# A change to a kernel

A Trainium2 kernel in raw Bass. Each change is traced through the code before it is run; then its result is given, and at the end why.

## The inputs

From the reference program:

~~~python
kernel_name = 'mk_gnn_resnorm_d4_gnn_r32_a93b61'
~~~

The reference program's inputs, by name, type and shape:

~~~text
x: float32 [3125, 256]
src: int32 [50000]
dst: int32 [50000]
edge_attr_50: float32 [50000, 50]
edge_type_2: int32 [50000]
edge_weight: float32 [50000]
L1_gnn_query: float32 [64, 256]
L1_gnn_gate_w1: float32 [512, 256]
L1_gnn_gate_b1: float32 [256]
L1_gnn_gate_w2: float32 [256, 256]
L1_gnn_gate_b2: float32 [256]
L1_gnn_W1: float32 [2, 768, 512]
L1_gnn_q1: float32 [512, 4]
L1_gnn_k1: float32 [512, 4]
L1_gnn_b1: float32 [512]
L1_gnn_W2: float32 [2, 512, 512]
L1_gnn_q2: float32 [512, 4]
L1_gnn_k2: float32 [512, 4]
L1_gnn_b2: float32 [512]
L1_gnn_W3: float32 [2, 512, 128]
L1_gnn_q3: float32 [128, 1]
L1_gnn_k3: float32 [128, 1]
L1_gnn_b3: float32 [128]
L1_gnn_proj_w: float32 [128, 256]
L1_gnn_proj_b: float32 [256]
L2_gnn_aw_W: float32 [256, 256]
L2_gnn_aw_b: float32 [256]
L2_gnn_m1_W: float32 [50, 256]
L2_gnn_m1_b: float32 [256]
L2_gnn_m2_W: float32 [256, 256]
L2_gnn_m2_b: float32 [256]
L2_gnn_o1_W: float32 [256, 256]
L2_gnn_o1_b: float32 [256]
L2_gnn_o2_W: float32 [256, 256]
L2_gnn_o2_b: float32 [256]
L3_gnn_W: float32 [256, 256]
L3_gnn_b: float32 [256]
~~~

## The kernel

This version passes the check below. Parts that the changes do not touch are left out, as marked.

~~~python
from contextlib import ExitStack
import numpy as np
import concourse.bass as bass
from concourse import mybir
F32 = mybir.dt.float32
I32 = mybir.dt.int32
ALU = mybir.AluOpType
ACT = mybir.ActivationFunctionType
AX = mybir.AxisListType
N, E, D = 3125, 50000, 256
P = 125
NT, ET = N // P, E // P
EC = 100
NEC = ET // EC
K = 64
R = 2 * K
CP, CA = 112, 7
NCH = CP * CA
G = 4
NG = NCH // G
STAGES = NG + 2
NCOL = (STAGES + 2) * G
LV = 6
# ... lines 24 to 27 left out
def host_constants():
    t = np.arange(R) % K
    masks = np.zeros((128, LV + 1, G, 128), np.float32)
    for lv in range(LV):
        b = t // (1 << lv)
        masks[:, lv] = ((b[:, None] + 1 == b[None, :]) & (b[None, :] % 2 == 1))[:, None, :]
    ident = np.eye(128, dtype=np.float32)
    masks[:, LV] = ident[:, None, :]
# ... lines 36 to 38 left out
    return dict(c_masks=masks, c_ident=ident, c_iota=np.ascontiguousarray(iota), c_column=column, c_tri=tri,
                c_low=np.ascontiguousarray(tri.T))
class Mem:
    def __init__(self, nc, phase):
        self.nc, self.phase, self.ctx, self.sems = nc, phase, ExitStack(), []
# ... lines 44 to 52 left out
    def ps(self, name, shape=(128, 512)):
        return self.ctx.enter_context(self.nc.psum_tensor(f"{self.phase}_{name}_ps", list(shape), F32))
# ... lines 55 to 57 left out
def layer0_order(nc, mem, dr, turns):
    raw = {n: mem.sb("r_" + n, [EC, NEC, P], I32) for n in ("src", "dst")}
    f = {n: mem.sb("f_" + n, [EC, NEC, P]) for n in ("src", "dst")}
    th = mem.sb("th", [EC, NEC, P])
    ident, tri, ones = mem.sb("ident", [128, 128]), mem.sb("tri", [128, 128]), mem.sb("ones", [128, 128])
# ... lines 63 to 65 left out
    one, through, row = mem.sb("one", [P, ET]), mem.sb("through", [P, ET]), mem.sb("row", [P, ET], I32)
    need = mem.sb("need", [1, 1])
    S8 = 8
    at, out = mem.sb("at", [P, 2, S8], I32), mem.sb("out", [P, 2, S8, 3])
    pst = [mem.ps(f"t{q}") for q in range(2)]
    before, tiles_sum = mem.ps("before"), mem.ps("tiles")
    landed, floats, turned, copied, touched, counted, placed, listed, nopped = (mem.sem(n) for n in (
        "landed", "floats", "turned", "copied", "touched", "counted", "placed", "listed", "nopped"))
    moved = [mem.sem(f"moved{q}") for q in range(2)]
    vec = nc.vector
    def tiles(name):
        return dr[name].rearrange("(c p l) -> p c l", p=EC, l=P)
    with nc.Block() as block:
        @block.sync
        def _(sp):
            for t, name in ((raw["src"], "src"), (raw["dst"], "dst"), (th, "edge_weight")):
                sp.dma_start(t[:], tiles(name)).then_inc(landed, 16)
            for t, name in ((ident, "c_ident"), (tri, "c_tri"), (column, "c_column"), (iota, "c_iota")):
                sp.dma_start(t[:], dr[name]).then_inc(landed, 16)
        @block.tensor
        def _(pe):
            pe.wait_ge(landed, 16 * 7)
            pe.wait_ge(floats, 1)
            for n in range(3 * NEC):
                field = (f["src"], f["dst"], th)[n // NEC]
                if n >= 2:
                    pe.wait_ge(copied, n - 1)
                nc.tensor.transpose(pst[n % 2][0:P, 0:EC], field[:, n % NEC, :], ident[0:EC, 0:EC]).then_inc(turned, 1)
# ... lines 94 to 97 left out
        def _(dve):
# ... lines 99 to 101 left out
            for n in ("src", "dst"):
# ... lines 103 to 122 left out
            vec.tensor_scalar(need[:], through[0:1, ET - 1:ET], 1.0 / (2 * G * K),
                              (3 * G * K - 1) / (2 * G * K) - 0.5 + 1 / 1024, ALU.mult, ALU.add)
            dve.drain()
            vec.tensor_tensor(others[:], number[:], place[:], ALU.subtract)
            vec.tensor_scalar(need[:], need[:], ROUND, None, ALU.add)
            dve.drain()
            vec.tensor_scalar(others[:], others[:], through[:, ET - 1:ET], None, ALU.add)
            vec.tensor_scalar(need[:], need[:], -ROUND, None, ALU.add)
            dve.drain()
            vec.tensor_copy(turns[:], need[:])
# ... lines 133 to 163 left out
def layer0_prepare(nc, mem, dr, col):
# ... lines 165 to 169 left out
    pk = mem.sb("pk", [CP, 4, CA, R])
    rh = mem.sb("rh", [CP, CA, R])
    ident = mem.sb("ident0", [128, 128])
    pst = [mem.ps(f"t0{q}", [128, 4, 128]) for q in range(2)]
    blank, landed, angles, sines = mem.sem("blank"), mem.sem("landed"), mem.sem("angles"), mem.sem("sines")
    packed, stored, turned, copied = mem.sem("packed"), mem.sem("stored"), mem.sem("turned"), mem.sem("copied")
    full, rest = CP - 1, E - (CP - 1) * W
    vec = nc.vector
    def steps(t):
        return t[:].rearrange("p (a k) -> p a k", k=K)
    with nc.Block() as block:
        @block.sync
        def _(sp):
# ... lines 183 to 187 left out
            sp.dma_start(ident[:], dr["c_ident"]).then_inc(landed, 16)
# ... lines 189 to 192 left out
            sp.dma_start(dr["rho"][NCH:NCOL, :], fi[0:NCOL - NCH, 0:R]).then_inc(stored, 16)
            sp.wait_ge(stored, 32)
        @block.vector
        def _(dve):
# ... lines 197 to 202 left out
            vec.tensor_scalar(k1[:], th[:], 1 / (2 * np.pi), ROUND, ALU.mult, ALU.add)
            vec.tensor_scalar(k2[:], th[:], 1 / (2 * np.pi), 0.25, ALU.mult, ALU.add)
            dve.drain()
            vec.tensor_scalar(k2[:], k2[:], ROUND, None, ALU.add)
            vec.tensor_scalar(k1[:], k1[:], -ROUND, None, ALU.add)
            dve.drain()
            vec.tensor_scalar(k2[:], k2[:], -ROUND, None, ALU.add)
            vec.scalar_tensor_tensor(y1[:], k1[:], -TWO_PI_HI, th[:], ALU.mult, ALU.add)
            dve.drain()
            vec.scalar_tensor_tensor(y2[:], k2[:], -TWO_PI_HI, th[:], ALU.mult, ALU.add)
            vec.scalar_tensor_tensor(v1[:], k1[:], -TWO_PI_LO, y1[:], ALU.mult, ALU.add)
            dve.drain()
            vec.tensor_scalar(y2[:], y2[:], float(np.pi / 2), None, ALU.add)
            vec.tensor_scalar(y1[:], v1[:], PI_SAFE, -PI_SAFE, ALU.min, ALU.max)
            dve.drain()
            vec.scalar_tensor_tensor(v2[:], k2[:], -TWO_PI_LO, y2[:], ALU.mult, ALU.add)
            dve.drain()
            vec.tensor_scalar(y2[:], v2[:], PI_SAFE, -PI_SAFE, ALU.min, ALU.max).then_inc(angles, 1)
            vec.tensor_scalar(rh[:, :, 0:K], steps(fi), 255.0, None, ALU.min)
            vec.tensor_scalar(rh[:, :, K:R], steps(fj), 255.0, None, ALU.min).then_inc(packed, 1)
            dve.drain()
            vec.tensor_tensor(v1[:], fi[:], fj[:], ALU.not_equal)
            vec.tensor_scalar(v2[:], fj[:], 256.0, None, ALU.is_lt)
            dve.drain()
            vec.scalar_tensor_tensor(k1[:], fi[:], 256.0, v1[:], ALU.is_lt, ALU.mult)
            vec.scalar_tensor_tensor(k2[:], fj[:], 1.0, v2[:], ALU.add, ALU.mult)
            dve.drain()
            vec.scalar_tensor_tensor(v1[:], fi[:], 1.0, k1[:], ALU.add, ALU.mult)
            for side in range(2):
                vec.tensor_scalar(pk[:, 2, :, side * K:side * K + K], steps(k2), -1.0, None, ALU.add)
            dve.drain()
            for side in range(2):
                vec.tensor_scalar(pk[:, 0, :, side * K:side * K + K], steps(v1), -1.0, None, ALU.add)
            vec.memset(fi[:], 0.0)
            vec.memset(col[:, :, NCH:NCOL], -1.0)
            dve.drain()
            for kind in (1, 3):
                vec.memset(col[:, kind, NCH:NCOL], 0.0)
            dve.drain()
            dve.nop().then_inc(packed, 1)
            dve.wait_ge(sines, 2)
            vec.tensor_scalar(pk[:, 1, :, 0:K], steps(cs), -1.0, None, ALU.add)
            vec.tensor_scalar(pk[:, 1, :, K:R], steps(sn), -1.0, None, ALU.mult)
            vec.tensor_copy(pk[:, 3, :, 0:K], steps(sn))
            vec.tensor_scalar(pk[:, 3, :, K:R], steps(cs), -1.0, None, ALU.add)
            dve.drain()
            dve.nop().then_inc(packed, 1)
            for a in range(CA):
                dve.wait_ge(turned, a + 1)
                vec.tensor_copy(col[:, :, a:NCH:CA], pst[a % 2][:, :, 0:CP]).then_inc(copied, 1)
        @block.scalar
        def _(act):
            act.wait_ge(angles, 1)
            nc.scalar.activation(sn[:], y1[:], ACT.Sin).then_inc(sines, 1)
            nc.scalar.activation(cs[:], y2[:], ACT.Sin).then_inc(sines, 1)
        @block.tensor
        def _(pe):
            pe.wait_ge(packed, 3)
            pe.wait_ge(landed, 16 * 3)
            for a in range(CA):
                if a >= 2:
                    pe.wait_ge(copied, a - 1)
                for kind in range(4):
                    last = nc.tensor.transpose(pst[a % 2][:, kind, 0:CP], pk[:, kind, a, :], ident[0:CP, 0:CP])
                last.then_inc(turned, 1)
def layer0_turn(nc, mem, dr, col, turns, mt):
    masks = mem.sb("masks", [128, LV + 1, G, 128])
    ident = mem.sb("ident1", [128, 128])
    iota = mem.sb("iota1", [128, 512])
    column = mem.sb("column1", [128, 3])
    rb = [mem.sb(f"rb{q}", [128, G, R]) for q in range(2)]
    sc = mem.sb("sc", [128, 4, G])
    lta, ltb, lt = mem.sb("lta", [128, G, R]), mem.sb("ltb", [128, G, R]), mem.sb("lt", [128, G, R])
    wta, wtb = mem.sb("wta", [128, G, D]), mem.sb("wtb", [128, G, D])
    wt = [mem.sb(f"wt{q}", [128, G, D]) for q in range(2)]
    lm = [mem.sb(f"lm{q}", [128, LV, G, R]) for q in range(2)]
    st = [mem.sb(f"st{q}", [128, 2, G, R]) for q in range(2)]
    wx = [mem.sb(f"wx{q}", [128, G, D]) for q in range(2)]
    xt = [mem.sb(f"xt{q}", [128, G, R]) for q in range(2)]
# ... lines 282 to 295 stand in the diff
            sp.dma_start(masks[:], dr["c_masks"]).then_inc(sems["consts"], 16)
            sp.dma_start(ident[:], dr["c_ident"]).then_inc(sems["consts"], 16)
            sp.dma_start(iota[:], dr["c_iota"]).then_inc(sems["consts"], 16)
            sp.dma_start(column[:], dr["c_column"]).then_inc(sems["consts"], 16)
            def load(group, q):
                rows = dr["rho"].rearrange("c r -> (c r)")[bass.ds(group * (G * R), G * R)]
                sp.dma_start(rb[q][:].rearrange("p g r -> p (g r)"), rows.partition_broadcast(128)).then_inc(
                    (sems["rb_in0"], sems["rb_in1"])[q], 16)
            load(0, 0)
            load(1, 1)
            need = sp.value_load(turns[:], min_val=1, max_val=STAGES // 2)
            with sp.Fori(0, STAGES // 2) as i:
                with sp.If(i < need):
                    for u in range(2):
                        sp.wait_ge(sems["rb_free"], 2 * i + u + 1)
                        if u == 0:
                            load(2 * i + 2, 0)
                        else:
                            load(2 * i + 3, 1)
            sp.wait_ge(sems["rb_in0"], need * 16 + 16)
            sp.nop().then_inc(sems["all_in"], 1)
            sp.wait_ge(sems["rb_in1"], need * 16 + 16)
            sp.nop().then_inc(sems["all_in"], 1)
        @block.vector
        def _(dve):
            def build(group, q, landed, parts):
                if 0 in parts:
                    dve.wait_ge((sems["rb_in0"], sems["rb_in1"])[q], landed)
                    vec.tensor_copy(sc[:], col[:, :, bass.ds(group * G, G)])
                    dve.drain()
                    if not isinstance(group, int):
                        dve.wait_ge(sems["w_made"], group)
                for g in parts:
                    a = (sc[:, 0, g:g + 1], sc[:, 1, g:g + 1], ALU.is_equal, ALU.mult)
                    b = (sc[:, 2, g:g + 1], sc[:, 3, g:g + 1], ALU.is_equal, ALU.mult)
                    vec.tensor_scalar(lta[:, g, :], rb[q][:, g, :], *a)
                    vec.tensor_scalar(ltb[:, g, :], rb[q][:, g, :], *b)
                    vec.tensor_scalar(wta[:, g, :], iota[:, 0:D], *a)
                    last = vec.tensor_scalar(wtb[:, g, :], iota[:, 0:D], *b)
                if G - 1 in parts:
                    last.then_inc(sems["w_parts"], 1)
                    dve.drain()
                    if not isinstance(group, int):
                        dve.wait_ge(sems["lt_masked"], group)
                    vec.tensor_tensor(lt[:], lta[:], ltb[:], ALU.add).then_inc(sems["lt_made"], 1)
            def pick(q):
                vec.tensor_scalar(st[q][:, 0], rb[q][:], column[:, 0:1], None, ALU.is_equal)
                vec.tensor_scalar(st[q][:, 1], rb[q][:], column[:, 1:2], None, ALU.is_equal)
# ... lines 344 to 354 stand in the diff
                dve.wait_ge(sems["u_made"], k * G + c + 1)
                vec.tensor_tensor(m[:].rearrange("p h c -> p (h c)"), psu[:], m[:].rearrange("p h c -> p (h c)"),
                                  ALU.add).then_inc(sems["m_grown"], 1)
                dve.drain()
            dve.wait_ge(sems["consts"], 64)
            vec.memset(m[:], 0.0)
            for q in range(2):
                vec.memset(st[q][:], 0.0)
                vec.memset(wx[q][:], 0.0)
            dve.drain()
            for h in range(2):
                vec.tensor_copy(m[:, h, 128 * h:128 * h + 128], ident[:])
# ... lines 367 to 373 stand in the diff
                with dve.If(i < need):
# ... lines 375 to 395 stand in the diff
            def mask(j, q):
                pool.wait_ge(sems["lt_made"], j + 1)
                pool.wait_ge(sems["wx_made"], j if not isinstance(j, int) else 1)
                tt(lm[q][:, 0], lt[:], masks[:, 0], ALU.mult).then_inc(sems["levels"], 1)
                for lv in range(1, LV):
                    last = tt(lm[q][:, lv], lt[:], masks[:, lv], ALU.mult)
                last.then_inc(sems["lt_masked"], 1)
                pool.wait_ge(sems["levels"], j + 1)
                tt(xt[q][:], lm[q][:, 0], masks[:, LV], ALU.add).then_inc(sems["x_made"], 1)
                pool.wait_ge(sems["w_parts"], j + 1)
                tt(wt[q][:], wta[:], wtb[:], ALU.add).then_inc(sems["w_made"], 1)
            pool.wait_ge(sems["consts"], 64)
            pool.nop().then_inc(sems["wx_made"], 1)
            mask(0, 0)
            need = pool.value_load(turns[:], min_val=1, max_val=STAGES // 2)
            with pool.Fori(0, STAGES // 2) as i:
                with pool.If(i < need):
                    for u in range(2):
# ... lines 414 to 425 stand in the diff
            need = act.value_load(turns[:], min_val=1, max_val=STAGES // 2)
            with act.Fori(0, STAGES // 2) as i:
                with act.If(i < need):
                    for u in range(2):
                        k = 2 * i + u
                        copy_y(k, 0)
                        for lv in range(1, LV):
                            copy_y(k, lv)
                            if lv <= G:
                                copy_r(k, lv - 1)
                        act.wait_ge(sems["wx_made"], k + 2)
                        for h in range(2):
                            last = nc.scalar.copy(wx[u][:, 2 * h:2 * h + 2, :], psw[:, 2 * h:2 * h + 2, :])
                        last.then_inc(sems["wx_copied"], 1)
        @block.tensor
        def _(pe):
# ... lines 442 to 470 stand in the diff
                    pe.wait_ge(sems["st_made"], k + 1)
                for h in range(2):
                    last = mm(psr[:, 0:D], st[q][:, h, c, :], m[:, h, :], start=(h == 0), stop=(h == 1))
                last.then_inc(sems["r_made"], 1)
            def make_u(k, q, c):
                pe.wait_ge(sems["r_copied"], k * G + c + 1)
                if c == 0:
                    pe.wait_ge(sems["wx_copied"], k + 1)
                for h in range(2):
                    last = mm(psu[:, h * D:h * D + D], wx[q][:, c, 128 * h:128 * h + 128], rs[:], start=True, stop=True)
                last.then_inc(sems["u_made"], 1)
            pe.wait_ge(sems["consts"], 64)
            need = pe.value_load(turns[:], min_val=1, max_val=STAGES // 2)
            with pe.Fori(0, STAGES // 2) as i:
                with pe.If(i < need):
                    for u in range(2):
                        k = 2 * i + u
                        start_x(k, u)
                        for lv in range(1, LV):
                            make_y(k, u, lv)
                            if lv <= G:
                                make_r(k, 1 - u, lv - 1)
# ... lines 493 to 509 stand in the diff
HF = 4
Q4 = U // HF
KS = -(-(ET + NT - 1) // U) * U
NODE_SHIFT = 0.5 / P - 0.5
def edge_lists(mem):
    shape = [EC, NEC, P]
    k = {n: mem.sb("k_" + n, shape) for n in ("nf", "nb", "nfirst", "nlast")}
    k["member"] = mem.sb("k_member", [EC, NEC, KS])
    k["nk"] = mem.sb("k_nk", [1, KS], I32)
    k["etile"] = mem.sb("k_etile", [1, KS + U], I32)
    k["cut"] = mem.sb("k_cut", [P, KS])
    k["dloc"] = mem.sb("k_dloc", [P, KS + U])
    k["w"] = mem.sb("k_w", [P, KS + U, 4])
    for n in ("row_step", "src_step"):
        k[n] = mem.sb("k_" + n, [P, KS], I32)
    for n in ("row_tile", "drow_tile", "src_tile", "dst_tile"):
        k[n] = mem.sb("k_" + n, [P, ET], I32)
    k["ncont"] = mem.sb("k_ncont", [4, ET + 1])
    k["ntile"] = mem.sb("k_ntile", [4, 2, ET])
    return k
def edge_order(nc, mem, dr, keep):
    shape = [EC, NEC, P]
    ints = {n: mem.sb("i_" + n, shape, I32) for n in ("src", "dst", "edge_type_2")}
    f = {n: mem.sb("f_" + n, shape) for n in ints}
    ew, row, drow, d1, tmp, tmp2 = (mem.sb(n, shape) for n in ("ew", "row", "drow", "d1", "tmp", "tmp2"))
    cut, one = mem.sb("cut", shape), mem.sb("one", shape)
    lo, hi, cnt, start, end, gap = (mem.sb(n, [EC, NEC]) for n in ("lo", "hi", "cnt", "start", "end", "gap"))
    gapb, eid = mem.sb("gapb", shape), mem.sb("eid", shape)
    column = mem.sb("column", [128, 3])
    ident, tri, ones = mem.sb("ident2", [128, 128]), mem.sb("tri", [128, 128]), mem.sb("ones2", [128, 128])
    iota = mem.sb("iota2", [128, 512])
    at_or_past = mem.sb("atp", [EC, NEC, KS])
    nk, valid, steps = mem.sb("nk", [P, KS]), mem.sb("valid", [P, KS]), mem.sb("stepf", [P, KS])
    edges = mem.sb("edges", [4, 2, ET])
    cont, single, both = mem.sb("cont", [4, ET + 1]), mem.sb("single", [4, ET]), mem.sb("both", [4, 2, ET])
    ps_start, pst, pss = mem.ps("start"), [mem.ps(f"t2{q}") for q in range(2)], [mem.ps(f"s2{q}") for q in range(2)]
    landed, floats, counted, placed = (mem.sem("o_" + n) for n in ("landed", "floats", "counted", "placed"))
    stored, back, turned, copied = (mem.sem("o_" + n) for n in ("stored", "back", "turned", "copied"))
    member, summed, taken, cosine = (mem.sem("o_" + n) for n in ("member", "summed", "taken", "cosine"))
    vec = nc.vector
    def tiles(name):
        return dr[name].rearrange("(c p l) -> p c l", p=EC, l=P)
    with nc.Block() as block:
        @block.sync
        def _(sp):
            for n, t in list(ints.items()) + [("edge_weight", ew)]:
                sp.dma_start(t[:], tiles(n)).then_inc(landed, 16)
            sp.dma_start(ident[:], dr["c_ident"]).then_inc(landed, 16)
            sp.dma_start(tri[:], dr["c_tri"]).then_inc(landed, 16)
            sp.dma_start(iota[:], dr["c_iota"]).then_inc(landed, 16)
            sp.dma_start(column[:], dr["c_column"]).then_inc(landed, 16)
            sp.wait_ge(floats, 1)
            with nc.allow_non_contiguous_dma(reason="one word per edge tile"):
                sp.dma_start(dr["ends"][0].rearrange("(c p) -> p c", p=EC), f["dst"][:, :, 0]).then_inc(stored, 16)
                sp.dma_start(dr["ends"][1].rearrange("(c p) -> p c", p=EC), f["dst"][:, :, P - 1]).then_inc(stored, 16)
            sp.wait_ge(stored, 32)
            sp.dma_start(edges[:].rearrange("h s e -> h (s e)"),
                         dr["ends"].rearrange("s e -> (s e)").partition_broadcast(4)).then_inc(back, 16)
        @block.vector
        def _(dve):
            dve.wait_ge(landed, 16 * 8)
            vec.memset(keep["dloc"][:], -1.0)
            vec.memset(keep["w"][:], 0.0)
            for n in ints:
                vec.tensor_copy(f[n][:], ints[n][:])
            vec.memset(ones[:], 1.0)
            vec.memset(one[:], 1.0)
            vec.memset(keep["etile"][:], 0)
            dve.drain()
            dve.nop().then_inc(floats, 1)
            fd = f["dst"]
            vec.scalar_tensor_tensor(row[:], f["edge_type_2"][:], float(N), f["src"][:], ALU.mult, ALU.add)
            vec.scalar_tensor_tensor(drow[:], f["edge_type_2"][:], float(N), fd[:], ALU.mult, ALU.add)
            vec.tensor_scalar(d1[:], fd[:], 1.0, None, ALU.add)
            vec.tensor_scalar(lo[:], fd[:, :, 0], 1.0 / P, NODE_SHIFT, ALU.mult, ALU.add)
            vec.tensor_scalar(hi[:], fd[:, :, P - 1], 1.0 / P, NODE_SHIFT, ALU.mult, ALU.add)
            dve.drain()
            vec.tensor_scalar(lo[:], lo[:], ROUND, -ROUND, ALU.add, ALU.add)
# ... lines 588 to 638 left out
            for n, dst in enumerate((nk, valid, steps, None, None, keep["cut"], None)):
                dve.wait_ge(summed, n + 1)
                ps = pss[n % 2][0:P, 0:KS]
                if n == 0:
                    vec.tensor_tensor(nk[:], ps, iota[0:P, 0:KS], ALU.add).then_inc(taken, 1)
                elif n == 1:
                    vec.tensor_copy(valid[:], ps).then_inc(taken, 1)
# ... lines 646 to 649 left out
                elif n == 2:
                    vec.scalar_tensor_tensor(steps[:], nk[:], -float(P), ps, ALU.mult, ALU.add).then_inc(taken, 1)
                    dve.drain()
                    vec.tensor_scalar(keep["dloc"][:, 0:KS], steps[:], -1.0, None, ALU.add)
                elif n == 6:
                    vec.tensor_copy(keep["etile"][0:1, 0:KS], ps[0:1, :]).then_inc(taken, 1)
                elif n in (3, 4):
                    vec.tensor_copy(keep[("row_step", "src_step")[n - 3]][:], ps).then_inc(taken, 1)
                else:
                    vec.tensor_copy(dst[:], ps).then_inc(taken, 1)
# ... lines 660 to 681 left out
        def _(pe):
            mm = nc.tensor.matmul
            pe.wait_ge(landed, 16 * 8)
            pe.wait_ge(counted, 1)
            for c in range(NEC):
                last = mm(ps_start[0:EC, c:c + 1], tri[0:EC, 0:EC], cnt[:, c:c + 1], start=True, stop=(c == 0))
                for b in range(c):
                    last = mm(ps_start[0:EC, c:c + 1], ones[0:EC, 0:EC], cnt[:, b:b + 1], start=False, stop=(b == c - 1))
            last.then_inc(placed, 1)
            pe.wait_ge(member, 1)
            for n, src in enumerate((gapb, one, d1, row, f["src"], cut, eid)):
                if n >= 2:
                    pe.wait_ge(taken, n - 1)
                for c in range(NEC):
                    last = mm(pss[n % 2][0:P, 0:KS], src[:, c, :], keep["member"][:, c, :], start=(c == 0), stop=(c == NEC - 1))
                last.then_inc(summed, 1)
            for n in range(4 * NEC):
                src = (row, drow, f["src"], f["dst"])[n // NEC]
                if n >= 2:
                    pe.wait_ge(copied, n - 1)
                nc.tensor.transpose(pst[n % 2][0:P, 0:EC], src[:, n % NEC, :], ident[0:EC, 0:EC]).then_inc(turned, 1)
def attention_weights(nc, mem, dr, keep, heads, layer):
# ... lines 704 to 710 left out
    ident = mem.sb("ident3", [128, 128])
# ... lines 712 to 715 left out
    pst = [mem.ps(f"t3{q}") for q in range(2)]
    psw = [mem.ps(f"w3{q}") for q in range(2)]
# ... lines 718 to 720 left out
    scored, turned, copied, landed = nm("scored"), nm("turned"), nm("copied"), nm("landed")
    summary, back, ready, exped, summed, taken = (nm(n) for n in ("summary", "back", "ready", "exped", "summed", "taken"))
    vec = nc.vector
    with nc.Block() as block:
        @block.gpsimd
        def _(pool):
            pool.wait_ge(landed, 16)
            with pool.Fori(0, ET // U) as i:
                for q in range(Q4):
                    half = slice(HF * q, HF * q + HF)
                    pool.wait_ge(used[q], i + 1)
                    for n, name in enumerate(("row_tile", "drow_tile")):
                        last = nc.gpsimd.tensor_copy(idx[:, n, half], keep[name][:, bass.ds(i * U + HF * q, HF)])
# ... lines 734 to 736 left out
                    for j in range(HF * q, HF * q + HF):
                        for n, (g, tab, sem) in enumerate(((gk, kt, k_in[q]), (gq, qt, q_in[q]))):
# ... lines 739 to 742 left out
        def _(dve):
            for q in range(Q4):
                dve.nop().then_inc(used[q], 1)
            with dve.Fori(0, ET // U) as i:
                for q in range(Q4):
                    half = slice(HF * q, HF * q + HF)
                    dve.wait_ge(k_in[q], (i + 1) * (16 * HF))
                    dve.wait_ge(q_in[q], (i + 1) * (16 * HF))
                    vec.tensor_tensor(raw[:, half], gk[:, half], gq[:, half], ALU.add).then_inc(used[q], 1)
                    dve.drain()
                    vec.scalar_tensor_tensor(al[:, bass.ds(i * U + HF * q, HF), :], raw[:, half], 0.2, raw[:, half],
# ... lines 754 to 792 left out
        def _(sp):
            sp.dma_start(ident[:], dr["c_ident"]).then_inc(landed, 16)
# ... lines 795 to 817 left out
        def _(pe):
            pe.wait_ge(landed, 16)
            pe.wait_ge(scored, 1)
            for c in range(NEC):
                if c >= 2:
                    pe.wait_ge(copied, c - 1)
                for h in range(H):
                    last = nc.tensor.transpose(pst[c % 2][0:EC, h * P:h * P + P], al[:, c * EC:c * EC + EC, h],
                                               ident[0:P, 0:P])
# ... lines 827 to 839 left out
def attention_sum(nc, mem, dr, keep, agg, table, heads, width, layer):
# ... lines 841 to 846 left out
    psa = [mem.ps(f"a4{j}") for j in range(HF)]
    psd = [mem.ps(f"d4{j}") for j in range(HF)]
    nm = lambda n: mem.sem(f"b{layer}_{n}")
    listed, nopped, x_in, used = nm("listed"), nm("nopped"), *([nm(f"{n}{q}") for q in range(Q4)] for n in "xu")
    landed, picked, weighed, summed, added = (nm(n) for n in ("landed", "picked", "weighed", "summed", "added"))
    vec = nc.vector
# ... lines 853 to 943 left out
    vec = nc.vector
# ... lines 945 to 954 left out
    vec = nc.vector
# ... lines 956 to 959 left out
def projection_buffers(mem, blocks, width, heads):
    outs = width // 128
    return dict(blocks=blocks, width=width, heads=heads, outs=outs,
                w=mem.sb("w", [128, blocks, 2, width]), wt=mem.sb("wt", [128, outs, 2, blocks * 128]),
                qk=mem.sb("qk", [128, outs, 2, heads]), wk=mem.sb("wk", [128, blocks, 2, 2 * heads]),
                psx=[mem.ps(f"x{r}") for r in range(2)], psk=mem.ps("k"))
# ... lines 966 to 986 left out
def project(nc, pr, blocks):
    mm, S = nc.tensor.matmul, 2 * pr["heads"]
    for r in range(2):
        for n, (x, b) in enumerate(blocks):
            mm(pr["psx"][r][0:P, 0:pr["width"]], x, pr["w"][:, b, r, :], start=(n == 0), stop=(n == len(blocks) - 1))
    for r in range(2):
        for n, (x, b) in enumerate(blocks):
            last = mm(pr["psk"][0:P, r * S:r * S + S], x, pr["wk"][:, b, r, :], start=(n == 0),
# ... lines 995 to 1003 left out
def nodes_gate(nc, mem, dr, mt):
    pr = projection_buffers(mem, 6, 512, 4)
    nl = norm_buffers(mem)
    xt, xn = mem.sb("xt", [128, 2, P]), mem.sb("xn", [P, NT, D])
# ... lines 1008 to 1011 left out
    ident = mem.sb("ident", [128, 128])
# ... lines 1013 to 1015 left out
    psy, pst, psg, psh, ps0 = (mem.ps(n) for n in ("y", "t", "g", "h", "0"))
    (landed, ones_made, spread, gate_c, scaled, bias_made, ready, y_made, x1_made, x1_stored, t_made, x1t_made, gh_made,
     ght_made, g_made, gt_made, x0t_made, x0_turned, x0_made, projected, table_made, done1, done2, table_stored) = (
        mem.sem(n) for n in (
            "landed", "ones_made", "spread", "gate_c", "scaled", "bias_made", "ready", "y_made", "x1_made", "x1_stored",
# ... lines 1021 to 1023 left out
    vec, mm = nc.vector, nc.tensor.matmul
    LOADS = PROJECTION_LOADS + 7
    with nc.Block() as block:
        @block.sync
        def _(sp):
# ... lines 1029 to 1034 left out
            sp.dma_start(ident[:], dr["c_ident"]).then_inc(landed, 16)
# ... lines 1036 to 1039 left out
            sp.dma_start(xt[:], dr["x_t2"][:, 0:P].rearrange("(b p) n -> p b n", p=128)).then_inc(xt_in, 16)
            with sp.Fori(0, NT) as t:
                sp.wait_ge(x1_made, t + 1)
                sp.dma_start(xt[:], dr["x_t2"][:, bass.ds(t * P + P, P)].rearrange("(b p) n -> p b n", p=128)).then_inc(xt_in, 16)
# ... lines 1044 to 1054 left out
        def _(pe):
            pe.wait_ge(landed, 16 * LOADS)
            for o in range(2):
                for b in range(2):
                    last = mm(psg[:, o:o + 1], gw1[:, 2 + b, 128 * o:128 * o + 128], qc[:, b:b + 1], start=(b == 0), stop=(b == 1))
# ... lines 1060 to 1063 left out
            for r in range(2):
                for b in range(2):
                    mm(pr["psx"][r][0:P, :], qb[:, b, :], pr["w"][:, 2 + b, r, :], start=(b == 0), stop=(b == 1))
            for r in range(2):
                for b in range(2):
                    last = mm(psh[0:P, 8 * r:8 * r + 8], qb[:, b, :], pr["wk"][:, 2 + b, r, :], start=(b == 0), stop=(b == 1))
            last.then_inc(bias_made, 1)
            pe.wait_ge(ready, 1)
            with pe.Fori(0, NT) as t:
                pe.wait_ge(xt_in, t * 16 + 16)
                for b in range(2):
                    last = mm(psy[0:P, 0:D], xt[:, b, :], mt[:, b, :], start=(b == 0), stop=(b == 1))
                last.then_inc(y_made, 1)
                pe.wait_ge(x1_made, t + 1)
                for b in range(2):
                    last = nc.tensor.transpose(pst[:, b * P:b * P + P], x1[:, 128 * b:128 * b + 128], ident[0:P, 0:P])
                last.then_inc(t_made, 1)
                pe.wait_ge(x1t_made, t + 1)
                for o in range(2):
                    for b in range(2):
                        last = mm(psg[:, o * P:o * P + P], gw1[:, b, 128 * o:128 * o + 128], x1t[:, b, :], start=(b == 0), stop=(b == 1))
                last.then_inc(gh_made, 1)
                pe.wait_ge(ght_made, t + 1)
                for o in range(2):
                    for b in range(2):
                        last = mm(psh[:, o * P:o * P + P], gw2[:, b, 128 * o:128 * o + 128], ght[:, b, :], start=(b == 0), stop=(b == 1))
                last.then_inc(g_made, 1)
                pe.wait_ge(x0t_made, t + 1)
                for b in range(2):
                    last = nc.tensor.transpose(ps0[0:P, 128 * b:128 * b + 128], x0t[:, b, :], ident[:])
# ... lines 1094 to 1097 left out
        def _(act):
            with act.Fori(0, NT) as t:
# ... lines 1100 to 1110 left out
                nc.scalar.copy(x0[:], ps0[0:P, 0:D]).then_inc(x0_made, 1)
        @block.vector
        def _(dve):
# ... lines 1114 to 1137 left out
            with dve.Fori(0, NT) as t:
                dve.wait_ge(y_made, t + 1)
                dve.nop().then_inc(ready, 1)
                vec.tensor_tensor(r1[:], psy[0:P, 0:D], xn[:, bass.ds(t, 1), :].rearrange("p o c -> p (o c)"), ALU.add)
# ... lines 1142 to 1159 left out
    vec, w = nc.vector, width // heads
# ... lines 1161 to 1169 left out
def nodes_attend(nc, mem, dr, agg, kept, bias, names, width, heads, first):
# ... lines 1171 to 1175 left out
    ident = mem.sb("ident", [128, 128])
    xsb, ksb = mem.sb("xsb", [P, 2, F]), mem.sb("ksb", [P, 2, 2 * H])
    pst = mem.ps("t")
    landed, wk_made, ready, h_made, turned, ht_made, projected, table_made, done, stored = (
        mem.sem(n) for n in ("landed", "wk_made", "ready", "h_made", "turned", "ht_made", "projected", "table_made",
                             "done", "stored"))
    vec = nc.vector
    LOADS = PROJECTION_LOADS + 2
    with nc.Block() as block:
        @block.sync
        def _(sp):
            sp.dma_start(bb[:], dr[bias].partition_broadcast(P)).then_inc(landed, 16)
            sp.dma_start(ident[:], dr["c_ident"]).then_inc(landed, 16)
# ... lines 1189 to 1196 left out
        def _(pe):
# ... lines 1198 to 1200 left out
            with pe.Fori(0, NT) as t:
                pe.wait_ge(h_made, t + 1)
                for b in range(4):
                    last = nc.tensor.transpose(pst[:, b * P:b * P + P], hc[:, 128 * b:128 * b + 128], ident[0:P, 0:P])
# ... lines 1205 to 1209 left out
        def _(act):
            with act.Fori(0, NT) as t:
                act.wait_ge(turned, t + 1)
                nc.scalar.copy(ht[:].rearrange("p b n -> p (b n)"), pst[:, 0:4 * P]).then_inc(ht_made, 1)
# ... lines 1214 to 1216 left out
                nc.scalar.copy(xsb[:, 1, :], pr["psx"][1][0:P, 0:F]).then_inc(table_made, 1)
# ... lines 1218 to 1241 left out
def nodes_mix(nc, mem, dr, agg):
# ... lines 1243 to 1246 left out
    ident = mem.sb("ident", [128, 128])
# ... lines 1248 to 1251 left out
    pst, pso, psu, psh = (mem.ps(n) for n in ("t", "o", "u", "h"))
# ... lines 1253 to 1256 left out
    vec, mm = nc.vector, nc.tensor.matmul
    with nc.Block() as block:
        @block.sync
        def _(sp):
# ... lines 1261 to 1264 left out
            sp.dma_start(ident[:], dr["c_ident"]).then_inc(landed, 16)
# ... lines 1266 to 1276 left out
        def _(pe):
            pe.wait_ge(landed, 16 * 6)
            with pe.Fori(0, NT) as t:
                pe.wait_ge(h_made, t + 1)
                nc.tensor.transpose(pst[:, 0:P], hc[:], ident[0:P, 0:P]).then_inc(turned, 1)
                pe.wait_ge(ht_made, t + 1)
                mm(pso[0:P, 0:D], ht[:], pw[:], start=True, stop=True).then_inc(o_made, 1)
                pe.wait_ge(x2_made, t + 1)
                for b in range(2):
                    last = nc.tensor.transpose(psu[:, b * P:b * P + P], x2[:, 128 * b:128 * b + 128], ident[0:P, 0:P])
                last.then_inc(x2_turned, 1)
                pe.wait_ge(x2t_made, t + 1)
                for b in range(2):
                    last = mm(psh[0:P, 0:D], x2t[:, b, :], aw[:, b, :], start=(b == 0), stop=(b == 1))
                last.then_inc(table, 1)
        @block.scalar
        def _(act):
            with act.Fori(0, NT) as t:
                act.wait_ge(turned, t + 1)
                nc.scalar.copy(ht[:], pst[:, 0:P]).then_inc(ht_made, 1)
# ... lines 1297 to 1300 left out
                nc.scalar.copy(x2t[:].rearrange("p b n -> p (b n)"), psu[:, 0:2 * P]).then_inc(x2t_made, 1)
# ... lines 1302 to 1329 left out
def filter_sum(nc, mem, dr, keep, agg):
# ... lines 1331 to 1334 left out
    iota, half = mem.sb("iota", [128, 512]), mem.sb("half", [128, 1])
# ... lines 1336 to 1339 left out
    ps1, ps2, ps3 = [mem.ps(f"1{q}", [128, 2, 512]) for q in range(2)], mem.ps("2", [128, HF, D]), mem.ps("3", [128, HF, D])
# ... lines 1341 to 1345 left out
    vec, mm = nc.vector, nc.tensor.matmul
    TURNS, U2 = KS // (2 * HF), 2 * HF
    with nc.Block() as block:
# ... lines 1349 to 1387 left out
        def _(pe):
            def hidden(n, q, landings):
# ... lines 1390 to 1392 left out
                for o in range(2):
                    last = mm(ps1[q][:, o, 0:C4], m1[0:51, 128 * o:128 * o + 128],
                              ea[0:51, q].rearrange("p j e -> p (j e)"), start=True, stop=True)
                last.then_inc(hid, 1)
            def filters(n, q):
# ... lines 1398 to 1400 left out
                for j in range(HF):
                    for b in range(2):
                        last = mm(ps2[0:P, j, :], h1[q][:, b, j * P:j * P + P], m2[:, b, :], start=(b == 0), stop=(b == 1))
# ... lines 1404 to 1410 left out
            with pe.Fori(0, TURNS) as i:
                for q in range(2):
# ... lines 1413 to 1417 left out
                    for j in range(HF):
                        last = mm(ps3[0:P, j, :], sel[:, j, :], ms[:, j, :], start=True, stop=True)
                    last.then_inc(summed, 1)
        @block.scalar
        def _(act):
            def log(parts):
# ... lines 1424 to 1429 left out
                for x, lg, made in parts[::-1]:
                    nc.scalar.activation(lg[:], lg[:], ACT.Ln, scale=0.5, bias=half[0:lg.shape[0], :]).then_inc(made, 1)
# ... lines 1432 to 1450 left out
        def _(dve):
# ... lines 1452 to 1463 left out
            vec.memset(half[:], 0.5)
# ... lines 1465 to 1501 left out
def nodes_filter(nc, mem, dr, agg):
    nl = norm_buffers(mem)
    w1, w2, w3 = (mem.sb(n, [128, 2, D]) for n in ("w1", "w2", "w3"))
    b1, half = mem.sb("b1", [128, 2]), mem.sb("half", [128, 1])
    b2, b3 = mem.sb("b2", [P, D]), mem.sb("b3", [P, D])
    ident = mem.sb("ident", [128, 128])
# ... lines 1508 to 1512 left out
    psa, psf, pso, psu, psh = (mem.ps(n) for n in ("a", "f", "o", "u", "h"))
# ... lines 1514 to 1517 left out
    vec, mm = nc.vector, nc.tensor.matmul
    with nc.Block() as block:
        @block.sync
        def _(sp):
# ... lines 1522 to 1527 left out
            sp.dma_start(ident[:], dr["c_ident"]).then_inc(landed, 16)
# ... lines 1529 to 1543 left out
        def _(pe):
            pe.wait_ge(landed, 16 * 7)
            with pe.Fori(0, NT) as t:
                pe.wait_ge(ag_made, t + 1)
                for b in range(2):
                    last = nc.tensor.transpose(psa[:, b * P:b * P + P], ag[:, 128 * b:128 * b + 128], ident[0:P, 0:P])
                last.then_inc(turned, 1)
                pe.wait_ge(at_made, t + 1)
                for o in range(2):
                    for b in range(2):
                        last = mm(psf[:, o * P:o * P + P], w1[:, b, 128 * o:128 * o + 128], at[:, b, :], start=(b == 0), stop=(b == 1))
                last.then_inc(hid, 1)
                pe.wait_ge(h1_made, t + 1)
                for b in range(2):
                    last = mm(pso[0:P, 0:D], h1[:, b, :], w2[:, b, :], start=(b == 0), stop=(b == 1))
                last.then_inc(o_made, 1)
                pe.wait_ge(x3_made, t + 1)
                for b in range(2):
                    last = nc.tensor.transpose(psu[:, b * P:b * P + P], x3[:, 128 * b:128 * b + 128], ident[0:P, 0:P])
                last.then_inc(x3_turned, 1)
                pe.wait_ge(x3t_made, t + 1)
                for b in range(2):
                    last = mm(psh[0:P, 0:D], x3t[:, b, :], w3[:, b, :], start=(b == 0), stop=(b == 1))
                last.then_inc(table, 1)
        @block.scalar
        def _(act):
            act.wait_ge(zeroed, 1)
            nc.scalar.copy(ag[:], agg[:, 0, 0:D]).then_inc(ag_made, 1)
            with act.Fori(0, NT) as t:
                act.wait_ge(turned, t + 1)
                nc.scalar.copy(at[:].rearrange("p b n -> p (b n)"), psa[:, 0:2 * P]).then_inc(at_made, 1)
                nc.scalar.copy(ag[:], agg[:, bass.ds(t + 1, 1), 0:D].rearrange("p o c -> p (o c)")).then_inc(ag_made, 1)
# ... lines 1576 to 1578 left out
                nc.scalar.activation(neg[:], neg[:], ACT.Ln, scale=0.5, bias=half[:]).then_inc(log_made, 1)
                norm_root(nc, act, nl, t)
                act.wait_ge(x3_turned, t + 1)
                nc.scalar.copy(x3t[:].rearrange("p b n -> p (b n)"), psu[:, 0:2 * P]).then_inc(x3t_made, 1)
        @block.vector
        def _(dve):
            vec.memset(half[:], 0.5)
# ... lines 1586 to 1609 left out
def source_sum(nc, mem, dr, keep):
# ... lines 1611 to 1617 left out
    before, off, tgt = mem.sb("before", [P, HF]), mem.sb("off", [P, HF]), mem.sb("tgt", [P, U], I32)
    ms = mem.sb("ms", [P, U, W])
    pss = [mem.ps(f"s{j}") for j in range(HF)]
    (landed, listed, nopped, summed, taken, eq_made, sums_made) = (mem.sem(n) for n in (
        "landed", "listed", "nopped", "summed", "taken", "eq_made", "sums_made"))
    x_in, s_in, free, done = ([mem.sem(f"{n}{q}") for q in range(2)] for n in ("x", "s", "f", "d"))
    vec = nc.vector
    TURNS = ET // U
    with nc.Block() as block:
# ... lines 1627 to 1683 left out
        def _(dve):
# ... lines 1685 to 1688 left out
            def tiles(i, first):
                for q in range(2):
                    half = slice(HF * q, HF * q + HF)
# ... lines 1692 to 1710 left out
                    vec.tensor_tensor(tgt[:, half], off[:], sf[:], ALU.add)
# ... lines 1712 to 1727 left out
    vec = nc.vector
# ... lines 1729 to 1772 left out
def build(nc, dr):
    for name, shape in (("ordered", (E, 3)), ("rho", (NCOL, R)), ("ends", (2, ET)), ("carry", (4, 4, ET)), ("x0", (N, D)), ("x1", (N, D)),
# ... lines 1775 to 1780 left out
    with phase("turned") as outer:
        mt = outer.sb("mt", [128, 2, D])
        with phase("steps") as columns:
# ... lines 1784 to 1789 left out
            with phase("turn") as mem:
                layer0_turn(nc, mem, dr, col, turns, mt)
        with phase("gate") as mem:
            nodes_gate(nc, mem, dr, mt)
# ... lines 1794 to 1828 left out
_INS = [
    "x", "src", "dst", "edge_type_2", "edge_weight", "L1_gnn_query", "L1_gnn_gate_w1", "L1_gnn_gate_b1",
# ... lines 1831 to 1834 left out
def kernel(**inputs):
# ... lines 1836 to 1847 left out
    build(nc, dr)
    r = run_bass_kernel_spmd(nc, [{"in_" + n: a for n, a in arrays.items()}], core_ids=[0])
    return r.results[0]["out_x"]
~~~

## The check

Each version is built for the chip and then run in the instruction-level simulator with its race detector on. The run must end, and the outputs must be finite and agree with the reference within bounds. A version can fail by a data race, a semaphore race, a deadlock, NaN or inf, wrong values, a read of memory that it has not written, or a refusal by the build. The simulator fills memory that was never written with NaN and refuses most reads of bytes that still belong to an earlier tile.

## Change 1, to the kernel above

~~~diff
--- before.py
+++ after.py
@@ -282,14 +282,19 @@
     xx, ysb = mem.sb("xx", [128, G, R]), mem.sb("ysb", [128, G, R])
     rs = mem.sb("rs", [128, D])
     m = mem.sb("m", [128, 2, D])
-    psy, psz, pszt, psr, psu = (mem.ps(n) for n in ("y", "z", "zt", "r", "u"))
+    psy, psz = ([mem.ps(f"{n}{h}") for h in range(2)] for n in ("y", "z"))
+    psr, psu = mem.ps("r"), mem.ps("u")
     psw = mem.ps("w", [128, G, D])
     sems = {n: mem.sem(n) for n in (
         "consts", "levels", "all_in", "rb_in0", "rb_in1", "rb_free", "lt_made", "lt_masked", "w_parts", "w_made", "st_made",
         "x_made", "y_made", "y_copied", "z_made", "x_grown", "wx_made", "wx_copied", "r_made", "r_copied", "u_made",
         "m_grown", "m_turned")}
     vec = nc.vector
-    YS = LV
+    W2 = G // 2 * R
+    def half(t, h):
+        return t[:].rearrange("p g r -> p (g r)")[:, W2 * h:W2 * h + W2]
+    def chunks(h):
+        return range(G // 2 * h, G // 2 * h + G // 2)
     with nc.Block() as block:
         @block.sync
         def _(sp):
@@ -344,11 +349,11 @@
                 dve.drain()
                 dve.nop().then_inc(sems["st_made"], 1)
                 dve.nop().then_inc(sems["rb_free"], 1)
-            def grow_x(k, q, lv):
-                dve.wait_ge(sems["z_made"], k * (LV - 1) + lv)
-                last = vec.tensor_tensor(xx[:], psz[:].rearrange("p (g r) -> p g r", g=G), xx[:], ALU.add)
+            def grow_x(k, q, lv, h):
+                dve.wait_ge(sems["z_made"], k * (2 * (LV - 1)) + 2 * lv - 1 + h)
+                last = vec.tensor_tensor(half(xx, h), psz[h][:, 0:W2], half(xx, h), ALU.add)
                 if lv < LV - 1:
-                    last = vec.tensor_tensor(xt[q][:], pszt[:].rearrange("p (g r) -> p g r", g=G), xt[q][:], ALU.add)
+                    last = vec.tensor_tensor(half(xt[q], h), psz[h][:, W2:2 * W2], half(xt[q], h), ALU.add)
                 last.then_inc(sems["x_grown"], 1)
                 dve.drain()
             def grow_m(k, c):
@@ -367,7 +372,8 @@
             dve.drain()
             dve.nop().then_inc(sems["m_grown"], 1)
             dve.nop().then_inc(sems["st_made"], 1)
-            dve.nop().then_inc(sems["x_grown"], 1)
+            for h in range(2):
+                dve.nop().then_inc(sems["x_grown"], 1)
             build(0, 0, 16, range(G))
             need = dve.value_load(turns[:], min_val=1, max_val=STAGES // 2)
             with dve.Fori(0, STAGES // 2) as i:
@@ -375,21 +381,21 @@
                     for u in range(2):
                         k = 2 * i + u
                         landed = i * 16 + 16 + 16 * u
-                        grow_x(k, u, 1)
-                        build(k + 1, 1 - u, landed, (0, 1))
-                        grow_m(k, 0)
-                        grow_x(k, u, 2)
-                        build(k + 1, 1 - u, landed, (2, 3))
-                        grow_m(k, 1)
-                        grow_x(k, u, 3)
-                        grow_m(k, 2)
-                        grow_x(k, u, 4)
-                        grow_m(k, 3)
+                        for lv in (1, 2):
+                            for h in range(2):
+                                grow_x(k, u, lv, h)
+                                build(k + 1, 1 - u, landed, (2 * (lv - 1) + h,))
+                            grow_m(k, lv - 1)
+                        for lv in (3, 4):
+                            for h in range(2):
+                                grow_x(k, u, lv, h)
+                            grow_m(k, lv - 1)
                         pick(u)
-                        grow_x(k, u, 5)
+                        for h in range(2):
+                            grow_x(k, u, 5, h)
             for kh in range(2):
                 dve.wait_ge(sems["m_turned"], kh + 1)
-                vec.tensor_copy(mt[:, kh, :], (psy, psz)[kh][:, 0:D])
+                vec.tensor_copy(mt[:, kh, :], psy[kh][:, 0:D])
         @block.gpsimd
         def _(pool):
             tt = nc.gpsimd.tensor_tensor
@@ -414,12 +420,13 @@
                         mask(2 * i + u + 1, 1 - u)
         @block.scalar
         def _(act):
-            act.nop().then_inc(sems["y_copied"], 1)
+            for h in range(2):
+                act.nop().then_inc(sems["y_copied"], 1)
             act.nop().then_inc(sems["wx_copied"], 1)
             def copy_y(k, n):
-                act.wait_ge(sems["y_made"], k * LV + n + 1)
-                dst = xx if n == 0 else ysb
-                nc.scalar.copy(dst[:].rearrange("p g r -> p (g r)"), psy[:]).then_inc(sems["y_copied"], 1)
+                for h in range(2):
+                    act.wait_ge(sems["y_made"], k * (2 * LV) + 2 * n + h + 1)
+                    nc.scalar.copy(half(xx if n == 0 else ysb, h), psy[h][:, 0:W2]).then_inc(sems["y_copied"], 1)
             def copy_r(k, c):
                 act.wait_ge(sems["r_made"], k * G + c + 1)
                 nc.scalar.copy(rs[:], psr[:, 0:D]).then_inc(sems["r_copied"], 1)
@@ -442,29 +449,32 @@
             mm = nc.tensor.matmul
             def start_x(k, q):
                 pe.wait_ge(sems["x_made"], k + 1)
-                pe.wait_ge(sems["y_copied"], k * LV + 1)
-                for g in range(G):
-                    last = nc.tensor.transpose(psy[:, g * R:g * R + R], xt[q][:, g, :], ident[:])
-                last.then_inc(sems["y_made"], 1)
+                for h in range(2):
+                    pe.wait_ge(sems["y_copied"], k * (2 * LV) + h + 1)
+                    for n, g in enumerate(chunks(h)):
+                        last = nc.tensor.transpose(psy[h][:, n * R:n * R + R], xt[q][:, g, :], ident[:])
+                    last.then_inc(sems["y_made"], 1)
             def make_y(k, q, lv):
                 if lv == 1:
                     pe.wait_ge(sems["lt_masked"], k + 1)
-                else:
-                    pe.wait_ge(sems["x_grown"], k * (LV - 1) + lv)
-                pe.wait_ge(sems["y_copied"], k * LV + lv + 1)
-                for g in range(G):
-                    last = mm(psy[:, g * R:g * R + R], lm[q][:, lv, g, :], xx[:, g, :], start=True, stop=True)
-                last.then_inc(sems["y_made"], 1)
+                for h in range(2):
+                    if lv > 1:
+                        pe.wait_ge(sems["x_grown"], k * (2 * (LV - 1)) + 2 * lv - 1 + h)
+                    pe.wait_ge(sems["y_copied"], k * (2 * LV) + 2 * lv + h + 1)
+                    for n, g in enumerate(chunks(h)):
+                        last = mm(psy[h][:, n * R:n * R + R], lm[q][:, lv, g, :], xx[:, g, :], start=True, stop=True)
+                    last.then_inc(sems["y_made"], 1)
             def make_z(k, q, lv):
-                pe.wait_ge(sems["y_copied"], k * LV + lv + 2)
-                if lv == 1:
-                    pe.wait_ge(sems["x_grown"], k * (LV - 1) + 1)
-                for g in range(G):
-                    last = mm(psz[:, g * R:g * R + R], xt[q][:, g, :], ysb[:, g, :], start=True, stop=True)
-                if lv < LV - 1:
-                    for g in range(G):
-                        last = mm(pszt[:, g * R:g * R + R], ysb[:, g, :], xt[q][:, g, :], start=True, stop=True)
-                last.then_inc(sems["z_made"], 1)
+                for h in range(2):
+                    pe.wait_ge(sems["y_copied"], k * (2 * LV) + 2 * lv + h + 3)
+                    if lv == 1:
+                        pe.wait_ge(sems["x_grown"], k * (2 * (LV - 1)) + 1 + h)
+                    for n, g in enumerate(chunks(h)):
+                        last = mm(psz[h][:, n * R:n * R + R], xt[q][:, g, :], ysb[:, g, :], start=True, stop=True)
+                    if lv < LV - 1:
+                        for n, g in enumerate(chunks(h)):
+                            last = mm(psz[h][:, W2 + n * R:W2 + n * R + R], ysb[:, g, :], xt[q][:, g, :], start=True, stop=True)
+                    last.then_inc(sems["z_made"], 1)
             def make_r(k, q, c):
                 pe.wait_ge(sems["m_grown"], k * G + c + 1)
                 if c == 0:
@@ -493,17 +503,17 @@
                             make_z(k, u, lv)
                             if lv <= G:
                                 make_u(k, 1 - u, lv - 1)
-                        pe.wait_ge(sems["x_grown"], k * (LV - 1) + LV)
+                        pe.wait_ge(sems["x_grown"], k * (2 * (LV - 1)) + 2 * LV)
                         pe.wait_ge(sems["w_made"], k + 1)
                         pe.wait_ge(sems["wx_copied"], k + 1)
                         for g in range(G):
                             last = mm(psw[:, g, :], xx[:, g, :], wt[u][:, g, :], start=True, stop=True)
                         last.then_inc(sems["wx_made"], 1)
             pe.wait_ge(sems["m_grown"], need * (2 * G) + 1)
-            pe.wait_ge(sems["y_copied"], need * (2 * LV) + 1)
+            pe.wait_ge(sems["y_copied"], need * (4 * LV) + 2)
             for kh in range(2):
                 for h in range(2):
-                    last = nc.tensor.transpose((psy, psz)[kh][:, 128 * h:128 * h + 128],
+                    last = nc.tensor.transpose(psy[kh][:, 128 * h:128 * h + 128],
                                                m[:, h, 128 * kh:128 * kh + 128], ident[:])
                 last.then_inc(sems["m_turned"], 1)
 U = 16
~~~

### Trace

1. Hunks in order.
 - Buffers: `psy, psz, pszt, psr, psu` become `psy[0..1]`, `psz[0..1]`, `psr`, `psu`; `YS` goes; `W2 = G // 2 * R` = 256; `half` and `chunks` are added.
 - `grow_x` gains `h`; it waits on `z_made` and increments `x_grown` once per half; zt now sits in `psz[h][:, 256:512]`.
 - Vector preamble: two `x_grown` increments.
 - Vector loop: `build` runs one chunk at a time; `mt` is read from `psy[kh]`.
 - Scalar: two `y_copied` increments up front; `copy_y` loops over halves.
 - Tensor: `start_x`, `make_y`, `make_z` loop over halves; the wait before psw, the final wait and the final transposes change.

2. Does PSUM still fit? Six tensors of [128, 512] fp32 take 2 KiB each, so six banks; `psw` [128, 4, 256] is 4 KiB, so two. The total is exactly 8 banks, and the Trainium skill's PSUM page gives 8 banks of 2 KiB. An enclosing phase that held one bank would break this. Lines 1784 to 1789 are left out. The old version used 7 banks here, so at most one could be held outside; `layer0_order` takes four and `layer0_prepare` two, so neither can still be open. The outer phase `turned` shows only `mt`, and `nodes_gate` beneath it also uses 5 + 2 + 1 = 8. Nothing printed takes a bank in the `steps` phase, whose printed uses are `col` and `turns`.

3. Shapes. `half(xx, h)` is [128, 256] and matches `psz[h][:, 0:W2]`. `chunks(0)` = 0, 1 and `chunks(1)` = 2, 3, which are columns 0:256 and 256:512 of the flattened tile. `psz[h][:, W2 + n * R:...]` ends at 256 + 128 + 128 = 512, within the bank. Each `tensor_tensor` has one PSUM and one SBUF input, which VectorE may take. Every y, z and zt product is one matmul with `start=True, stop=True`, so clearing the bank's written bits for zt leaves the z data in place, as it accumulates nothing. No name `pszt` or `YS` survives in the function.

4. `y_made` and `y_copied`. Does each wait name its own half? In stage k, `start_x` brings `y_made` to 12k+1 and 12k+2; `make_y(lv, h)` brings it to 12k+2lv+h+1. `copy_y(k, n)` waits for `k * (2 * LV) + 2 * n + h + 1`, the same number. After the two nops, copy (k, n, h) leaves `y_copied` at 12k+2n+h+3.
 - `start_x(0)`: waits 1 and 2, met by the nops. `start_x(k)` waits 12k+h+1, which is copy (k-1, 5, h): 12k-12+10+h+3.
 - `make_y(lv, h)` waits 12k+2lv+h+1, copy (lv-1, h): the bank is free, and for lv = 1 this is also the xx half it reads.
 - `make_z(lv, h)` waits 12k+2lv+h+3, copy (lv, h), its ysb half.
 For k = 3, lv = 5, h = 1: the wait is 50, and copy (3, 5, 1) gives 36+10+1+3 = 50. The counts meet.

5. `z_made` and `x_grown`. `make_z(k, lv, h)` brings `z_made` to 10k+2(lv-1)+h+1 = 10k+2lv-1+h, and `grow_x` waits for exactly that. `x_grown` starts at 2, so `grow_x(lv, h)` leaves 10k+2lv+h+1. `make_y(lv, h)` for lv > 1 waits 10k+2lv-1+h, which is grow (lv-1, h). `make_z` at lv = 1 waits 10k+1+h: for k = 0 the nops, for k = 1 it is 11+h, grow (0, 5, h). The wait before psw, 10k+12, is grow (k, 5, 1). Each semaphore is incremented by one engine in a fixed order, so no wait can be met by a different half.

6. Can TensorE write a bank that is being read? `psz[h]` at level lv+1 follows `make_y(lv+1, h)` in the queue, whose `x_grown` wait covers the grow of (lv, h). That increment is on `last`, the second reader when lv < 5. At lv = 1 the explicit wait does it. `psy[h]` is covered by step 4. ScalarE reading `psy[0]` while TensorE fills `psy[1]` uses two banks, so the collision rule is not met. VectorE reading `psz[0]` while `psz[1]` is written is the same case. Disjoint banks settle it.

7. SBUF hazards by half. `copy_y(k, lv, h)` overwrites ysb half h; its last readers are `make_z(lv-1, h)` matmuls, before `make_y(lv, h)` in the queue. The TensorE page states that MATMULs complete in program order, so `y_made` covers them. `grow_x` overwrites xx half h after `make_y(lv, h)` has read it, which precedes the `z_made` matmul; the xt half is read only by `make_z(lv, h)` itself, and `z_made` is on the last matmul, zt included where present. `copy_y(k, 0)` overwrites xx after psw of k-1, earlier in the queue than `start_x(k)`, and psw had waited for both final grows. GpSimd's next xt is still guarded by `wx_made >= j`.

8. `build` in single chunks. Parts are (0,), (1,), (2,), (3,): `2 * (lv - 1) + h` gives 0, 1, 2, 3. Part 0 copies `sc`, drains, and waits `w_made >= k+1`; part 3 contains `G - 1`, increments `w_parts`, drains and waits `lt_masked`. Could the part 0 wait, now ahead of `grow_x(k, 1, 1)`, close a cycle? `w_made` = k+1 comes from `mask(k)`, which needs `lt_made` k+1 from the earlier `build(k)` and `wx_made` k (the initial nop alone serves k = 1), psw of an older stage. Neither depends on stage k's second half. `rb_in` for k+1 depends on an earlier `pick` or initial load. No cycle forms there.

9. Order across engines for stage 0: start_x h0, h1; copies h0, h1; y1; r0; z1 h0, h1; grow h0, build, grow h1, build; u0; grow_m. `make_y(2, 0)` needs only grow (1, 0). `make_u` needs `r_copied`, which follows `copy_y(0, 1)` on ScalarE, whose inputs are already made. `grow_m(k, 0)` needs u0, queued after z1. Level 5 has no r or u, and `pick` still comes between `grow_m(k, 3)` and the last grows. Progress continues through each stage.

10. Ending. There are 2·need stages, so `y_copied` ends at 12·2·need+2 = need·24+2, as waited: both psy banks are free. The transposes fill columns 0:256 of `psy[0]`, then `psy[1]`; `m_turned` 1 and 2 gate the matching VectorE reads. The greatest count, 99·24+2 = 2378, is an ordinary number; the Trainium skill does not say where a semaphore's range ends.

11. Weighing: no fault was found. The riskiest new access is TensorE refilling `psz[h]` with z and zt in one bank while VectorE may still read it; `pe.wait_ge(sems["x_grown"], k * (2 * (LV - 1)) + 2 * lv - 1 + h)` closes it, with the lv = 1 wait in `make_z`. The remaining doubt is the exactly full PSUM. The forecast is a pass.

Verdict before the run: it passes the check (chance of passing: 90 in 100).

### Result

The version passed the check.

## Why change 1 passed

A near version failed with a data race:

~~~text
PsumBankConflict: PSUM bank conflict (core 0): Activation READ(turn_y_ps) and the earlier PE WRITE(turn_y_ps) both use PSUM bank 0, partitions 0-31, and nothing orders them: the earlier instruction is PE instruction #46 and engine Activation is only synchronized with PE instructions through #44.
Prior Instruction I-1132 :  PE Matmult out=[dt.float32@turn_y_ps_set+384:[[512, 128], [1, 128]]] in=[dt.float32@turn_ident1_sb_set:[[128, 128], [1, 128]], dt.float32@turn_xt0_sb_set+384:[[512, 128], [1, 128]]] start_tensor_calc=True stop_tensor_calc=True is_transpose=True tile_size=(128, 128) tile_position=(0, 0)  update:S[turn_y_made]++1
[cut]
~~~

From that version to this one (the hunks that bear on the fault; 2 others are left out):

~~~diff
--- before.py
+++ after.py
@@ -283,5 +283,6 @@
     rs = mem.sb("rs", [128, D])
     m = mem.sb("m", [128, 2, D])
-    psy, psz, pszt, psr, psu = (mem.ps(n) for n in ("y", "z", "zt", "r", "u"))
+    psy, psz = ([mem.ps(f"{n}{h}") for h in range(2)] for n in ("y", "z"))
+    psr, psu = mem.ps("r"), mem.ps("u")
     psw = mem.ps("w", [128, G, D])
     sems = {n: mem.sem(n) for n in (
@@ -351,7 +352,7 @@
             def grow_x(k, q, lv, h):
                 dve.wait_ge(sems["z_made"], k * (2 * (LV - 1)) + 2 * lv - 1 + h)
-                last = vec.tensor_tensor(half(xx, h), psz[:, W2 * h:W2 * h + W2], half(xx, h), ALU.add)
+                last = vec.tensor_tensor(half(xx, h), psz[h][:, 0:W2], half(xx, h), ALU.add)
                 if lv < LV - 1:
-                    last = vec.tensor_tensor(half(xt[q], h), pszt[:, W2 * h:W2 * h + W2], half(xt[q], h), ALU.add)
+                    last = vec.tensor_tensor(half(xt[q], h), psz[h][:, W2:2 * W2], half(xt[q], h), ALU.add)
                 last.then_inc(sems["x_grown"], 1)
                 dve.drain()
@@ -426,5 +427,5 @@
                 for h in range(2):
                     act.wait_ge(sems["y_made"], k * (2 * LV) + 2 * n + h + 1)
-                    nc.scalar.copy(half(xx if n == 0 else ysb, h), psy[:, W2 * h:W2 * h + W2]).then_inc(sems["y_copied"], 1)
+                    nc.scalar.copy(half(xx if n == 0 else ysb, h), psy[h][:, 0:W2]).then_inc(sems["y_copied"], 1)
             def copy_r(k, c):
                 act.wait_ge(sems["r_made"], k * G + c + 1)
@@ -451,6 +452,6 @@
                 for h in range(2):
                     pe.wait_ge(sems["y_copied"], k * (2 * LV) + h + 1)
-                    for g in chunks(h):
-                        last = nc.tensor.transpose(psy[:, g * R:g * R + R], xt[q][:, g, :], ident[:])
+                    for n, g in enumerate(chunks(h)):
+                        last = nc.tensor.transpose(psy[h][:, n * R:n * R + R], xt[q][:, g, :], ident[:])
                     last.then_inc(sems["y_made"], 1)
             def make_y(k, q, lv):
@@ -461,6 +462,6 @@
                         pe.wait_ge(sems["x_grown"], k * (2 * (LV - 1)) + 2 * lv - 1 + h)
                     pe.wait_ge(sems["y_copied"], k * (2 * LV) + 2 * lv + h + 1)
-                    for g in chunks(h):
-                        last = mm(psy[:, g * R:g * R + R], lm[q][:, lv, g, :], xx[:, g, :], start=True, stop=True)
+                    for n, g in enumerate(chunks(h)):
+                        last = mm(psy[h][:, n * R:n * R + R], lm[q][:, lv, g, :], xx[:, g, :], start=True, stop=True)
                     last.then_inc(sems["y_made"], 1)
             def make_z(k, q, lv):
@@ -469,9 +470,9 @@
                     if lv == 1:
                         pe.wait_ge(sems["x_grown"], k * (2 * (LV - 1)) + 1 + h)
-                    for g in chunks(h):
-                        last = mm(psz[:, g * R:g * R + R], xt[q][:, g, :], ysb[:, g, :], start=True, stop=True)
+                    for n, g in enumerate(chunks(h)):
+                        last = mm(psz[h][:, n * R:n * R + R], xt[q][:, g, :], ysb[:, g, :], start=True, stop=True)
                     if lv < LV - 1:
-                        for g in chunks(h):
-                            last = mm(pszt[:, g * R:g * R + R], ysb[:, g, :], xt[q][:, g, :], start=True, stop=True)
+                        for n, g in enumerate(chunks(h)):
+                            last = mm(psz[h][:, W2 + n * R:W2 + n * R + R], ysb[:, g, :], xt[q][:, g, :], start=True, stop=True)
                     last.then_inc(sems["z_made"], 1)
             def make_r(k, q, c):
~~~

The place most likely to break was the handover of half a level: `start_x` increments `y_made` after two transposes, so ScalarE may copy half 0 while TensorE still writes half 1. Here `psy, psz = ([mem.ps(f"{n}{h}") for h in range(2)] ...)` gives each half its own tensor of one bank (128 × 512 fp32, 2 KiB per partition), so the overlap never meets in a bank.

The near version already had the half counts but one `psy`. Its message names Activation READ of `turn_y_ps` against PE WRITE #46, the transpose at column 384 (g = 3), in bank 0, partitions 0-31, with Activation synchronised only through #44. The half-0 copy reads columns 0 to 255, the write is at 384 to 511: disjoint bytes, same bank.

The deciding rule is per bank and quadrant, not per address. The message applies it, and the Trainium skill's PSUM page says the same. In the kernel before the change, one `y_made` increment followed all four transposes and one copy read the whole bank.

The near version's shared `psz` and `pszt` gave VectorE and TensorE the same exposure; likely a conflict too, not run. In the new version z and zt of one half share a bank, and one `z_made` increment follows both.

The trace in hindsight. The forecast was right. Step 6 decided it: "ScalarE reading `psy[0]` while TensorE fills `psy[1]` uses two banks". Step 11 ranks the refill of `psz[h]` as riskiest instead, though the half-copy overlap is what the near version failed on.

Step 7 is false in "the xt half is read only by `make_z(lv, h)` itself": `start_x` also transposes `xt[q][:, g, :]`. Those reads come earlier on TensorE, so its conclusion holds.

The recounted waits agree: 12 per stage for y, 10 for z and grow, 50 at k = 3, 24·need + 2 at the end, 2378 at 99 turns. Step 2 rested partly on left-out lines 1784 to 1789; the pass settles that 8 banks fit. A semaphore's range on the chip stays open.

To carry over. When a PSUM tile's handover is split into parts so that one engine reads a part while TensorE writes the next, check that the parts lie in different banks or quadrants; disjoint columns of one bank still conflict.
